# A change to a kernel

A Trainium2 kernel in Tile for eight cores. Each change is traced through the code before it is run; then its result is given, and at the end why.

## The inputs

From the reference program:

~~~python
kernel_name = 'mk_decoder_preln_d1_seqx_r8_3c0315'
~~~

The reference program's inputs, by name, type and shape, before any split over the cores:

~~~text
x: bfloat16 [8, 128, 512]
ctx_4096: bfloat16 [8, 128, 512]
L0_attn_W_in: bfloat16 [2048, 512]
L0_attn_conv_w: bfloat16 [1024, 4]
L0_attn_conv_b: bfloat16 [1024]
L0_attn_W_x: bfloat16 [64, 1024]
L0_attn_W_dt: bfloat16 [1024, 32]
L0_attn_b_dt: bfloat16 [1024]
L0_attn_A_log: bfloat16 [1024, 16]
L0_attn_D: bfloat16 [1024]
L0_attn_W_out: bfloat16 [512, 1024]
L0_xattn_Wq: bfloat16 [4096, 512]
L0_xattn_Wk: bfloat16 [1024, 512]
L0_xattn_Wv: bfloat16 [1024, 512]
L0_xattn_Wd: bfloat16 [512, 4096]
L0_ffn_A_w: bfloat16 [512, 512]
L0_ffn_B_w: bfloat16 [512, 512]
L0_ffn_Wq_w: bfloat16 [16, 512]
L0_ffn_keys: bfloat16 [64, 16]
~~~

## The kernel

This version passes the check below.

~~~python
from concourse import mybir
import concourse.bass as bass
from concourse.libnrt import PhysicalAddress, get_dma_mask_from_physical, logical_to_physical_core_id
from concourse.masks import make_identity
AF = mybir.ActivationFunctionType
ALU = mybir.AluOpType
AX = mybir.AxisListType
BF = mybir.dt.bfloat16
F32 = mybir.dt.float32
PSUM = bass.MemoryType.PSUM
NEG = -1.0e30
GM = 3
SC_ = 128.0 ** -0.5
T = 128
CORES = ("core_a", "core_b", "hbm")
def input_shard_spec():
    return {"x": (CORES, None, None), "ctx_4096": (CORES, None, None)}
def kernel(tc, ins, outs):
    nc = tc.nc
    with tc.tile_pool(name="const", bufs=1) as cp, tc.tile_pool(name="accp", bufs=1, space=PSUM) as accp:
        _body(tc, nc, ins, outs, cp, accp)
def pairs(ap, n):
    return ap.unsqueeze(2).to_broadcast([128, n, 64, 2])
def _body(tc, nc, ins, outs, cp, accp):
    V, S, G, PE = nc.vector, nc.scalar, nc.gpsimd, nc.tensor
    SY = nc.sync
    p1_pool = tc.tile_pool(name="phase1", bufs=1)
    p1 = p1_pool.__enter__()
    ET = mybir.EngineType
    sched = tc.manual_schedule(engines={ET.PE, ET.Activation, ET.DVE, ET.Pool})
    sched.__enter__()
    x_in = cp.tile([T, 512], BF, name="x_in")
    SY.dma_start(x_in[:], ins["x"][0])
    w_in = p1.tile([128, 4, 2048], BF, name="w_in")
    def load_win(j):
        SY.dma_start_transpose(w_in[:, :, j * 512:(j + 1) * 512], ins["L0_attn_W_in"][j * 512:(j + 1) * 512, :])
    cb8 = p1.tile([8, 128], BF, name="cb8")
    S.dma_start(cb8[:], ins["L0_attn_conv_b"].rearrange("(b p) -> b p", p=128))
    cw8 = p1.tile([8, 128, 4], BF, name="cw8")
    S.dma_start(cw8[:], ins["L0_attn_conv_w"].rearrange("(b p) k -> b p k", p=128))
    wdt = p1.tile([128, 8, 32], BF, name="wdt")
    S.dma_start(wdt[:], ins["L0_attn_W_dt"].rearrange("(p j) r -> p j r", j=8))
    load_win(0)
    load_win(1)
    al = p1.tile([128, 8, 16], BF, name="al")
    SY.dma_start(al[:], ins["L0_attn_A_log"].rearrange("(b p) n -> p b n", p=128))
    wx = p1.tile([128, 8, 64], BF, name="wx")
    SY.dma_start_transpose(wx[:], ins["L0_attn_W_x"][:, :])
    load_win(2)
    wdtT = p1.tile([33, 1024], BF, name="wdtT")
    SY.dma_start(wdtT[32:33, :], ins["L0_attn_b_dt"].rearrange("(o c) -> o c", o=1))
    dsk8 = p1.tile([8, 128], BF, name="dsk8")
    SY.dma_start(dsk8[:], ins["L0_attn_D"].rearrange("(b p) -> b p", p=128))
    load_win(3)
    wr_q = cp.tile([16, 512], BF, name="wr_q")
    keys = cp.tile([64, 16], BF, name="keys")
    ctxT = cp.tile([128, 4, T], BF, name="ctxT")
    SY.dma_start_transpose(ctxT[:], ins["ctx_4096"][0])
    wk = cp.tile([128, 4, 1024], BF, name="wk")
    SY.dma_start_transpose(wk[:], ins["L0_xattn_Wk"][:, :])
    wout = p1.tile([128, 8, 512], BF, name="wout")
    SY.dma_start_transpose(wout[:], ins["L0_attn_W_out"][:, :])
    SY.dma_start(wr_q[:], ins["L0_ffn_Wq_w"][:, :])
    SY.dma_start(keys[:], ins["L0_ffn_keys"][:, :])
    wv = cp.tile([128, 4, 1024], BF, name="wv")
    SY.dma_start_transpose(wv[:], ins["L0_xattn_Wv"][:, :])
    wqn = p1.tile([128, 4 * GM, 512], BF, name="wqn")
    SY.dma_start(wqn[:], ins["L0_xattn_Wq"][0:GM * 512, :].rearrange("(h p) d -> p h d", p=128))
    wq = cp.tile([128, 4, 4096 - GM * 512], BF, name="wq")
    nq = (4096 - GM * 512) // 2
    for i in range(2):
        SY.dma_start_transpose(wq[:, :, i * nq:(i + 1) * nq], ins["L0_xattn_Wq"][GM * 512 + i * nq:GM * 512 + (i + 1) * nq, :])
    wd = cp.tile([128, 32, 512], BF, name="wd")
    for i in range(2):
        SY.dma_start_transpose(wd[:, i * 16:(i + 1) * 16, :], ins["L0_xattn_Wd"][:, i * 2048:(i + 1) * 2048])
    aw = cp.tile([128, 4, 512], BF, name="aw")
    SY.dma_start_transpose(aw[:], ins["L0_ffn_A_w"][:, :])
    bw = cp.tile([128, 4, 512], BF, name="bw")
    SY.dma_start_transpose(bw[:], ins["L0_ffn_B_w"][:, :])
    ident = cp.tile([128, 128], BF, name="ident")
    make_identity(nc, ident[:])
    ident_b = ident[:].rearrange("p (l t) -> p l t", t=2).unsqueeze(1)
    mask = cp.tile([128, 128], BF, name="mask")
    G.memset(mask[:], 0.0)
    G.affine_select(out=mask[:], in_=mask[:], compare_op=ALU.is_ge, fill=NEG, base=0,
                    pattern=[[-1, 128]], channel_multiplier=1)
    oneh = p1.tile([8, 8, 128], BF, name="oneh")
    G.memset(oneh[:], 1.0)
    G.affine_select(out=oneh[:], in_=oneh[:], compare_op=ALU.is_equal, fill=0.0, base=0,
                    pattern=[[-1, 8], [0, 128]], channel_multiplier=1)
    wz = cp.tile([128, 512], BF, name="wz")
    V.memset(wz[:], 0.0)
    nhalf = cp.tile([128, 4], F32, name="nhalf")
    V.memset(nhalf[:], -0.5)
    onesr = cp.tile([1, 128], BF, name="onesr")
    V.memset(onesr[:], 1.0)
    xpad = p1.tile([128, 8, T + 3], BF, name="xpad")
    V.memset(xpad[:, :, 0:3], 0.0)
    tsT = cp.tile([33, T], BF, name="tsT")
    V.memset(tsT[32:33, :], 1.0)
    epsr = cp.tile([1, 1], BF, name="epsr")
    V.memset(epsr[:], (32 * 1e-6) ** 0.5)
    dA = []
    for i in range(6):
        t = p1.tile([128, 4, T], F32, name=f"dA{i}")
        V.memset(t[:, :, 0:1], 0.0)
        dA.append(t)
    def layernorm_T(srcs, dstT, psA, psB, tag, gain=1.0, scaled=True):
        st = cp.tile([T, 12], F32, name=f"st_{tag}")
        mv = cp.tile([T, 2], F32, name=f"mv_{tag}")
        ve = cp.tile([T, 1], F32, name=f"ve_{tag}")
        rs = cp.tile([T, 1], F32, name=f"rs_{tag}")
        nb = cp.tile([T, 1], F32, name=f"nb_{tag}")
        xa = cp.tile([T, 256], BF, name=f"xa_{tag}")
        xb = cp.tile([T, 256], BF, name=f"xb_{tag}")
        V.bn_stats(st[:, 0:6], srcs[0])
        V.bn_stats(st[:, 6:12], srcs[1])
        V.bn_aggr(mv[:], st[:])
        if scaled:
            V.tensor_scalar(ve[:], mv[:, 1:2], 1e-5, None, op0=ALU.add)
            G.tensor_tensor(rs[:], ve[:], nhalf[:, 0:1], op=ALU.pow)
            V.scalar_tensor_tensor(nb[:], mv[:, 0:1], -1.0, rs[:], op0=ALU.mult, op1=ALU.mult)
            S.activation(xb[:], srcs[1], AF.Identity, bias=nb[:], scale=rs[:])
            V.tensor_scalar(xa[:], srcs[0], mv[:, 0:1], rs[:], op0=ALU.subtract, op1=ALU.mult)
        else:
            V.tensor_scalar(nb[:], mv[:, 0:1], -1.0, None, op0=ALU.mult)
            S.activation(xb[:], srcs[1], AF.Identity, bias=nb[:])
            V.tensor_scalar(xa[:], srcs[0], mv[:, 0:1], None, op0=ALU.subtract)
            V.tensor_scalar(ve[:], mv[:, 1:2], 1e-5, None, op0=ALU.add)
            G.tensor_tensor(rs[:], ve[:], nhalf[:, 0:1], op=ALU.pow)
        for x_, ps in ((xa, psA), (xb, psB)):
            for k in range(2):
                PE.transpose(ps[:, k, :], x_[:, k * 128:(k + 1) * 128], ident[:])
        V.tensor_scalar(dstT[:, 0:2, :], psA[:], gain, None, op0=ALU.mult)
        S.mul(dstT[:, 2:4, :], psB[:], gain)
        return rs
    def warm(ps, n):
        for _ in range(n):
            PE.matmul(ps, wz[:, 0:128], wz[:], start=True, stop=True)
    u = p1.tile([128, 8, T], BF, name="u")
    sg = p1.tile([128, 8, T], BF, name="sg")
    uT = p1.tile([T, 8, 128], BF, name="uT")
    xnT = p1.tile([128, 4, T], BF, name="xnT")
    dB = p1.tile([T, 16, T], BF, name="dB")
    Cbc = p1.tile([128, 16, T], BF, name="Cbc")
    negA = cp.tile([128, 8, 16], F32, name="negA")
    diag_cw = p1.tile([128, 32, 128], BF, name="diag_cw")
    diag_D = p1.tile([128, 8, 128], BF, name="diag_D")
    KT = cp.tile([128, 8, T], BF, name="KT")
    VV = cp.tile([T, 8, 128], BF, name="VV")
    QK = cp.tile([128, GM, 4, 4, T], BF, name="QK")
    wrT = cp.tile([128, 4, 64], BF, name="wrT")
    th = p1.tile([128, 4, T], BF, name="th")
    dtu = p1.tile([128, 8, T], BF, name="dtu")
    bankA = accp.tile([T, 512], F32, name="bankA")
    bankB = accp.tile([T, 512], F32, name="bankB")
    acc = [bankA[:, 0:256], bankB[:, 0:256]]
    def acc_mm(lhsT, rhs, start=False, stop=False):
        for j in range(2):
            PE.matmul(acc[j], lhsT, rhs[:, j * 256:(j + 1) * 256], start=start, stop=stop, skip_group_check=True)
    dt_pool = tc.tile_pool(name="dtp", bufs=1, space=PSUM)
    dtp = dt_pool.__enter__()
    dtPs = [dtp.tile([128, 4, T], F32, name=f"dtP{j}") for j in range(2)]
    wp_pool = tc.tile_pool(name="wp", bufs=3, space=PSUM)
    wpp = wp_pool.__enter__()
    pp = ptp = wpp
    if True:
        warm(bankA[:], 8)
        for h in range(2):
            PE.matmul(dtPs[h][:], cb8[:], oneh[:, h * 4:(h + 1) * 4, :], start=True, stop=False, skip_group_check=True)
        trA = ptp.tile([128, 2, T], BF, name="trA", tag="w")
        trB = ptp.tile([128, 2, T], BF, name="trB", tag="w")
        layernorm_T([x_in[:, 0:256], x_in[:, 256:512]], xnT, trA, trB, "a")
        prs = []
        def proj(h):
            pr = pp.tile([128, 4, T], F32, name="pr", tag="w")
            for b in range(4):
                for k in range(4):
                    c = (h * 4 + b) * 128
                    PE.matmul(pr[:, b, :], w_in[:, k, c:c + 128], xnT[:, k, :], start=(k == 0), stop=(k == 3))
            prs.append(pr)
        cst = ptp.tile([128, 4, 8], BF, name="cst", tag="w")
        for k in range(4):
            PE.transpose(cst[:, k, :], cw8[:, :, k], ident[0:8, 0:8])
        cw2 = p1.tile([128, 8, 4, 2], BF, name="cw2")
        V.tensor_copy(cw2[:], cst[:].rearrange("p k b -> p b k").unsqueeze(3).to_broadcast([128, 8, 4, 2]))
        cw2f = cw2[:].rearrange("p b k t -> p (b k) t")
        proj(0)
        def diag_build(h):
            V.tensor_tensor(diag_cw[:, h * 16:(h + 1) * 16, :].rearrange("p n (l t) -> p n l t", t=2),
                            ident_b.to_broadcast([128, 16, 64, 2]), pairs(cw2f[:, h * 16:(h + 1) * 16, :], 16), op=ALU.mult)
        diag_build(0)
        S.copy(xpad[:, 0:4, 3:], prs[0][:])
        trw = ptp.tile([32, 8, 128], BF, name="trw", tag="w")
        for j in range(8):
            PE.transpose(trw[:, j, :], wdt[:, j, :], ident[:])
        proj(1)
        diag_build(1)
        V.tensor_copy(xpad[:, 4:8, 3:], prs[1][:])
        G.tensor_scalar(negA[:], al[:], 80.0, None, op0=ALU.min)
        S.activation(negA[:], negA[:], AF.Exp)
        S.preload_act_table(AF.Silu)
        G.tensor_scalar(negA[:], negA[:], -1.0, None, op0=ALU.mult)
        V.tensor_copy(wdtT[0:32, :].rearrange("r (p j) -> r j p", j=8), trw[:])
        for h in range(2):
            pc = dtPs[h]
            for b in range(4):
                bb = h * 4 + b
                for j in range(4):
                    PE.matmul(pc[:, b, :], diag_cw[:, bb * 4 + j, :], xpad[:, bb, j:j + T], start=False,
                              stop=(b == 3 and j == 3), skip_group_check=True)
            S.activation(u[:, h * 4:(h + 1) * 4, :], pc[:], AF.Silu)
        pgs = []
        def gate(h, lo=0, hi=4):
            if lo == 0:
                pgs.append(dtPs[0] if h else pp.tile([128, 4, T], F32, name="pg", tag="w"))
            pg = pgs[h]
            for b in range(lo, hi):
                for k in range(4):
                    c = 1024 + (h * 4 + b) * 128
                    PE.matmul(pg[:, b, :], w_in[:, k, c:c + 128], xnT[:, k, :], start=(k == 0), stop=(k == 3))
        gate(0, 0, 2)
        sp = ptp.tile([T, 33], F32, name="sp", tag="w")
        PE.matmul(sp[:, 32:33], onesr[:], epsr[:], start=True, stop=True)
        for b in range(8):
            PE.matmul(sp[:, 0:32], u[:, b, :], wx[:, b, 0:32], start=(b == 0), stop=(b == 7))
        s4 = cp.tile([T, 4], F32, name="s4")
        r4 = cp.tile([T, 4], F32, name="r4")
        sq = cp.tile([T, 40], BF, name="sq")
        S.activation(sq[:, 0:33], sp[:, 0:33], AF.Square, scale=32.0 ** -0.5, accum_out=s4[:, 0:1])
        G.tensor_tensor(r4[:, 0:1], s4[:, 0:1], nhalf[:, 0:1], op=ALU.pow)
        sbc = ptp.tile([T, 32], F32, name="sbc", tag="w")
        for b in range(8):
            PE.matmul(sbc[:], u[:, b, :], wx[:, b, 32:64], start=(b == 0), stop=(b == 7))
        S.activation(sq[:, 0:16], sbc[:, 0:16], AF.Square, scale=0.25, accum_out=s4[:, 1:2])
        S.activation(sq[:, 16:32], sbc[:, 16:32], AF.Square, scale=0.25, accum_out=s4[:, 2:3])
        gate(0, 2, 4)
        S.activation(sg[:, 0:4, :], pgs[0][:], AF.Silu)
        V.tensor_scalar(s4[:, 1:3], s4[:, 1:3], 1e-6, None, op0=ALU.add)
        G.tensor_tensor(r4[:, 1:3], s4[:, 1:3], nhalf[:, 1:3], op=ALU.pow)
        tsn = cp.tile([T, 32], BF, name="tsn")
        V.tensor_scalar(tsn[:], sp[:, 0:32], r4[:, 0:1], None, op0=ALU.mult)
        S.preload_act_table(AF.Softplus)
        warm(bankA[:], 2)
        trt = ptp.tile([32, T], BF, name="trt", tag="w")
        PE.transpose(trt[:], tsn[:], ident[:])
        warm(bankA[:], 1)
        V.tensor_copy(tsT[0:32, :], trt[:])
        for b in range(8):
            PE.matmul(dtPs[b // 4][:, b % 4, :], wdtT[:, b * 128:(b + 1) * 128], tsT[:], start=True, stop=True)
        Bn2 = cp.tile([T, 16, 2], BF, name="Bn2")
        V.tensor_scalar(Bn2[:], sbc[:, 0:16].unsqueeze(2).to_broadcast([T, 16, 2]), r4[:, 1:2], None, op0=ALU.mult)
        Cn = cp.tile([T, 16], BF, name="Cn")
        V.tensor_scalar(Cn[:], sbc[:, 16:32], r4[:, 2:3], None, op0=ALU.mult)
        for h in range(2):
            S.activation(dtPs[h][:], dtPs[h][:], AF.Softplus)
        S.preload_act_table(AF.Exp)
    def dbuild(h):
        (G if h else V).tensor_tensor(dB[:, h * 8:(h + 1) * 8, :].rearrange("p n (l t) -> p n l t", t=2),
                        ident_b.to_broadcast([128, 8, 64, 2]), pairs(Bn2[:, h * 8:(h + 1) * 8, :], 8), op=ALU.mult)
    pcbs = {}
    def cbc_mm(q):
        if q < 2:
            pcb = wpp.tile([128, 4, T], F32, name="pcb", tag="w")
        else:
            pcb = (bankA if q == 2 else bankB)[:].rearrange("p (n t) -> p n t", n=4)
        for n in range(4):
            PE.matmul(pcb[:, n, :], Cn[:, q * 4 + n:q * 4 + n + 1].to_broadcast([T, 128]), ident[:], start=True, stop=True)
        pcbs[q] = pcb[:] if q < 2 else pcb
    def cbc_evac(q):
        (V.tensor_copy if q < 2 else S.copy)(Cbc[:, q * 4:(q + 1) * 4, :], pcbs.pop(q))
    trus = {}
    def dtu_mul(h):
        V.tensor_tensor(dtu[:, h * 4:h * 4 + 4, :], dtPs[h][:], u[:, h * 4:h * 4 + 4, :], op=ALU.mult)
    def dtu_tr(h):
        tru = wpp.tile([128, 4, T], BF, name="tru", tag="w")
        for b in range(4):
            PE.transpose(tru[:, b, :], dtu[:, h * 4 + b, :], ident[:])
        trus[h] = tru
    def dtu_evac(h):
        (S.copy if h else V.tensor_copy)(uT[:, h * 4:h * 4 + 4, :], trus.pop(h)[:])
    with tc.tile_pool(name="yp", bufs=1, space=PSUM) as ypp, tc.tile_pool(name="hs", bufs=3) as hp:
        ybank = ypp.tile([128, 4, T], F32, name="ybank")
        ws, hhs, pds, ys = {}, {}, {}, {}
        def W(s):
            b, q = divmod(s, 4)
            w = wpp.tile([128, 4, T], F32, name="w", tag="w")
            for _ in range(1 if s < 2 or s in (16, 21, 23) or s >= 25 else 2):
                PE.matmul(w[:], uT[:, b, :], dB[:, q * 4:(q + 1) * 4, :], start=True, stop=True)
            ws[s] = w
        def E(s):
            b, q = divmod(s, 4)
            for n in range(4):
                S.activation(dA[s % 6][:, n, 1:], dtPs[b // 4][:, b % 4, 1:], AF.Exp, scale=negA[:, b, q * 4 + n:q * 4 + n + 1])
        def SC(s):
            if s % 2 == 0:
                hhs[s // 2] = hp.tile([128, 8, T], BF, name="hh")
                pds[s // 2] = hp.tile([128, 8, T], BF, name="pd")
            o = hhs[s // 2][:, (s % 2) * 4:(s % 2) * 4 + 4, :]
            V.tensor_tensor_scan(o.rearrange("p n l -> p (n l)"), dA[s % 6][:].rearrange("p n l -> p (n l)"),
                                 ws.pop(s)[:].rearrange("p n l -> p (n l)"), 0.0, ALU.mult, ALU.add)
        def PM(eng, h, lo, hi):
            c = (h % 2) * 8
            eng.tensor_tensor(pds[h][:, lo:hi, :], hhs[h][:, lo:hi, :], Cbc[:, c + lo:c + hi, :], op=ALU.mult)
        def Y(h):
            b = h // 2
            if h % 2 == 0:
                ys[b] = ybank[:, b % 4, :]
                PE.matmul(ys[b], diag_D[:, b, :], u[:, b, :], start=True, stop=False)
            for n in range(8):
                PE.matmul(ys[b], ident[:], pds[h][:, n, :], start=False, stop=(h % 2 == 1 and n == 7))
        def YG(b):
            yg = hp.tile([128, T], BF, name="yg")
            if b < 4:
                V.tensor_tensor(yg[:], ys.pop(b), sg[:, b, :], op=ALU.mult)
            else:
                V.scalar_tensor_tensor(yg[:], ys.pop(b), 0.5, sg[:, b, :], op0=ALU.mult, op1=ALU.mult)
            acc_mm(yg[:], wout[:, b, :], stop=(b == 7))
        kps = {}
        def kv_mm(j):
            kp = dtPs[0]
            if j < 2:
                for g in range(4):
                    for k in range(4):
                        c = (j * 4 + g) * 128
                        PE.matmul(kp[:, g, :], wk[:, k, c:c + 128], ctxT[:, k, :], start=(k == 0), stop=(k == 3))
            else:
                for k in range(4):
                    PE.matmul(kp[:], ctxT[:, k, :], wv[:, k, (j - 2) * 512:(j - 1) * 512], start=(k == 0), stop=(k == 3))
            kps[j] = kp
        def kv_evac(j):
            dst = KT if j < 2 else VV
            S.copy(dst[:, (j % 2) * 4:(j % 2) * 4 + 4, :], kps.pop(j)[:])
        mps = {}
        def qk_mm(m):
            mp = wpp.tile([128, 4, T], F32, name="mp", tag="w") if 7 <= m < 10 else dtPs[m % 2]
            for k in range(4):
                PE.matmul(mp[:, k, :], wqn[:, m, k * 128:(k + 1) * 128], KT[:, m // 4, :], start=True, stop=True)
            mps[m] = mp
        def qk_evac(m):
            S.mul(QK[:, m // 4, :, m % 4, :], mps.pop(m)[:], SC_)
        dbuild(0)
        dbuild(1)
        cbc_mm(0)
        cbc_mm(1)
        cbc_evac(0)
        dtu_mul(0)
        dtu_tr(0)
        cbc_mm(2)
        cbc_mm(3)
        cbc_evac(1)
        dtu_evac(0)
        W(0)
        dtu_mul(1)
        W(1)
        E(0)
        E(1)
        csd = wpp.tile([128, 8], BF, name="csd", tag="w")
        PE.transpose(csd[:], dsk8[:], ident[0:8, 0:8])
        dsk2 = cp.tile([128, 8, 2], BF, name="dsk2")
        E(2)
        E(3)
        mw = {27: (0,), 28: (1, 2), 29: (3, 4), 30: (5,), 31: (6,)}
        for s in range(32):
            if s + 2 < 32:
                W(s + 2)
            if s + 4 < 32:
                E(s + 4)
            SC(s)
            if s == 5:
                acc_mm(ident[:], x_in[:], start=True)
            if s == 0:
                V.tensor_copy(dsk2[:], csd[:].unsqueeze(2).to_broadcast([128, 8, 2]))
                G.tensor_tensor(diag_D[:].rearrange("p n (l t) -> p n l t", t=2), ident_b.to_broadcast([128, 8, 64, 2]),
                                pairs(dsk2[:], 8), op=ALU.mult)
                cbc_evac(2)
            if s == 1:
                cbc_evac(3)
            if s == 7:
                dtu_tr(1)
            if s == 9:
                dtu_evac(1)
            if s == 14:
                gate(1)
            if s == 16:
                S.activation(th[:], pgs[1][:], AF.Tanh, scale=0.5)
            if s == 18:
                V.scalar_tensor_tensor(sg[:, 4:8, :], th[:], 1.0, pgs[1][:], op0=ALU.add, op1=ALU.mult)
            if s in (19, 21, 23, 25):
                kv_mm((s - 19) // 2)
            if s in (20, 22, 24, 27):
                kv_evac((s - 20) // 2)
            if (s % 4 == 3 and 4 < s < 31) or s == 30:
                YG((s + 1) // 4 - 2 if s < 30 else 6)
            if s % 2 == 1:
                h = s // 2
                if h < 15:
                    PM(G, h, 0, 8)
                if h >= 1:
                    Y(h - 1)
            for m in mw.get(s, ()):
                qk_mm(m)
                qk_evac(m)
        PM(V, 15, 0, 4)
        PM(V, 15, 4, 8)
        Y(15)
        for m in (7, 8):
            qk_mm(m)
            qk_evac(m)
        YG(7)
        qk_mm(9)
        qk_evac(9)
        qk_mm(10)
        qk_mm(11)
    wp_pool.__exit__(None, None, None)
    p1_pool.__exit__(None, None, None)
    p2_pool = tc.tile_pool(name="phase2", bufs=1)
    p2 = p2_pool.__enter__()
    fin = [p2.tile([T, 256], BF, name=f"fin{j}") for j in range(2)]
    every = [p2.tile([T, 7, 256], BF, name=f"every{j}") for j in range(2)]
    x2T = p2.tile([128, 4, T], BF, name="x2T")
    with tc.tile_pool(name="s_p", bufs=2, space=PSUM) as spp, \
            tc.tile_pool(name="t_p", bufs=1, space=PSUM) as tpp, tc.tile_pool(name="o_p", bufs=1, space=PSUM) as oopp, \
            tc.tile_pool(name="as", bufs=3, reuse_waits="tile") as ap:
        wps = spp.tile([128, 4, T], F32, name="wps", tag="sp_")
        warm(wps[:].rearrange("p a b -> p (a b)"), 2)
        tr2a = tpp.tile([128, 2, T], BF, name="tr2a", tag="t")
        tr2b = oopp.tile([128, 2, T], BF, name="tr2b", tag="oP")
        rs2 = layernorm_T(acc, x2T, tr2a, tr2b, "b", scaled=False)
        nrs2 = p2.tile([T, 1], F32, name="nrs2")
        V.tensor_scalar(nrs2[:], rs2[:], -1.0, None, op0=ALU.mult)
        qk_evac(10)
        qk_evac(11)
        for j in range(2):
            G.memset(every[j][:].bitcast(F32), 0.0)
        cc_cm = tc.collective(replica_groups=[list(range(8))], shared_outs=[every[0][:], every[1][:]], sems=2)
        cc = cc_cm.__enter__()
        qps = {}
        qTs, sps, Ps, sms, Pns, pTs, oTs, nss, nms = {}, {}, {}, {}, {}, {}, {}, {}, {}
        def S1(g, lo=0, hi=4):
            qp = dtPs[(g + 1) % 2]
            for h in range(lo, hi):
                c = ((g - GM) * 4 + h) * 128
                for k in range(4):
                    PE.matmul(qp[:, h, :], wq[:, k, c:c + 128], x2T[:, k, :], start=(k == 0), stop=(k == 3))
            qps[g] = qp
        def QT(g):
            qTs[g] = ap.tile([128, 4, T], BF, name="qT", bufs=4)
            V.tensor_scalar(qTs[g][:], qps.pop(g)[:], SC_, None, op0=ALU.mult)
        def S2(g):
            sp_ = spp.tile([T, 4, T], F32, name="sp_", tag="sp_")
            if g < GM:
                for k in range(4):
                    PE.matmul(sp_[:].rearrange("p h k -> p (h k)"), x2T[:, k, :], QK[:, g, k].rearrange("p h k -> p (h k)"), start=(k == 0), stop=(k == 3))
                sps[g] = sp_
                return
            q = qTs.pop(g)
            for h in range(4):
                PE.matmul(sp_[:, h, :], q[:, h, :], KT[:, g, :], start=True, stop=True)
            sps[g] = sp_
        def SM(g):
            sp_ = sps.pop(g)
            nm = ap.tile([T, 4], F32, name="nm")
            ns = nss[g] = ap.tile([T, 4, T], F32, name="ns")
            nms[g] = nm
            for h in range(4):
                V.tensor_tensor_reduce(ns[:, h, :], sp_[:, h, :], mask[:], nrs2[:], 3.0e38, ALU.add, ALU.min, nm[:, h:h + 1])
        def SE(g, lo=0, hi=4):
            ns, nm = nss[g], nms[g]
            if lo == 0:
                Ps[g] = ap.tile([T, 4, T], BF, name="P")
                sms[g] = ap.tile([T, 4], F32, name="sm")
            for h in range(lo, hi):
                S.activation(Ps[g][:, h, :], ns[:, h, :], AF.Exp, bias=nm[:, h:h + 1], scale=-1.0, accum_out=sms[g][:, h:h + 1])
        def NR(g):
            rc = ap.tile([T, 4, 2], BF, name="rc")
            with nc.allow_low_precision("softmax weights are rounded to bf16"):
                V.reciprocal(rc[:], sms.pop(g)[:].unsqueeze(2).to_broadcast([T, 4, 2]))
            Pns[g] = ap.tile([T, 4, T], BF, name="Pn")
            (G if g in NRP else V).tensor_tensor(Pns[g][:].rearrange("p n (l t) -> p n l t", t=2), Ps.pop(g)[:].rearrange("p n (l t) -> p n l t", t=2),
                            pairs(rc[:], 4), op=ALU.mult)
        def S3(g):
            pTp = tpp.tile([128, 4, T], BF, name="pTp", tag="t")
            Pn = Pns.pop(g)
            for h in range(4):
                PE.transpose(pTp[:, h, :], Pn[:, h, :], ident[:])
            pTs[g] = ap.tile([128, 4, T], BF, name="pT")
            V.tensor_copy(pTs[g][:], pTp[:])
        def S4(g):
            oP = dtPs[g // 4] if g in (3, 5) else oopp.tile([128, 4, T], F32, name="oP", tag="oP")
            PE.matmul(oP[:], VV[:, g, :], pTs.pop(g)[:], start=True, stop=True)
            oTs[g] = ap.tile([128, 4, T], BF, name="oT", bufs=6)
            (V.tensor_copy if g in ODV else S.copy)(oTs[g][:], oP[:])
        def S5(g, lo=0, hi=4):
            oT = oTs[g]
            for j, h in [(j, h) for j in range(2) for h in range(lo, hi)] if g == 7 else [(j, h) for h in range(lo, hi) for j in range(2)]:
                PE.matmul(acc[j], oT[:, h, :], wd[:, g * 4 + h, j * 256:(j + 1) * 256], start=False,
                          stop=(g == 7 and h == 3), skip_group_check=True)
        rw = {}
        def router_w(j):
            if j == 0:
                rw["t"] = spp.tile([16, 64], BF, name="trk", tag="sp_")
                PE.transpose(rw["t"][:], keys[:], ident[0:64, 0:64])
            elif j == 1:
                rw["k"] = p2.tile([16, 64], BF, name="kT")
                S.copy(rw["k"][:], rw["t"][:])
            elif j == 2:
                rw["p"] = spp.tile([128, 4, 64], F32, name="pw", tag="sp_")
                for k in range(4):
                    PE.matmul(rw["p"][:, k, :], wr_q[:, k * 128:(k + 1) * 128], rw["k"][:], start=True, stop=True)
            else:
                S.mul(wrT[:], rw["p"][:], 0.5)
        ODV = (4,)
        NRP = (0, 1, 2)
        LSE = (3, 4)
        S2(0)
        S2(1)
        for i in range(8):
            if i >= 2:
                NR(i - 2)
            SM(i)
            if i not in LSE:
                SE(i)
            if 1 <= i < 6:
                QT(i + 2)
            if 1 <= i < 7:
                S2(i + 1)
            if i >= 5:
                S5(i - 5, 2, 4)
            if i >= 3:
                S4(i - 3)
            if i in LSE:
                SE(i)
            if i == 3:
                S1(6, 0, 2)
            if 4 <= i < 7:
                S5(i - 4, 0, 2)
            if i == 4:
                S1(7, 0, 2)
            if i >= 2:
                S3(i - 2)
            if i + GM < 8:
                S1(i + GM, 2 * (i in (3, 4)))
        router_w(0)
        router_w(1)
        NR(6)
        S5(3)
        S5(4, 0, 2)
        S4(5)
        router_w(2)
        S3(6)
        NR(7)
        S5(4, 2, 4)
        S4(6)
        S5(5, 0, 2)
        S3(7)
        S5(5, 2, 4)
        S5(6, 0, 1)
        S4(7)
        S5(6, 1, 4)
        router_w(3)
        S5(7)
    dt_pool.__exit__(None, None, None)
    with tc.tile_pool(name="f_p", bufs=1, space=PSUM) as fp:
        x3T = p2.tile([128, 4, T], BF, name="x3T")
        tr3a = fp.tile([128, 2, T], BF, name="tr3a", tag="ta")
        tr3b = fp.tile([128, 2, T], BF, name="tr3b", tag="tb")
        zps = [fp.tile([T, 32, 8], F32, name=f"zp{j}") for j in range(2)]
        wps = fp.tile([T, 512], F32, name="wps", tag="wps")
        warm(wps[:], 5)
        rs3 = layernorm_T(acc, x3T, tr3a, tr3b, "c", gain=2.0, scaled=False)
        rp = fp.tile([T, 64], F32, name="rp", tag="rp")
        for k in range(4):
            PE.matmul(rp[:], x3T[:, k, :], wrT[:, k, :], start=(k == 0), stop=(k == 3))
        for j in range(2):
            for k in range(4):
                PE.matmul(zps[j][:].rearrange("p e r -> p (e r)"), x3T[:, k, :], aw[:, k, j * 256:(j + 1) * 256], start=(k == 0), stop=(k == 3))
        warm(wps[:], 3)
        m8 = p2.tile([T, 8], F32, name="m8")
        V.max(m8[:], rp[:])
        s1 = p2.tile([T, 64], F32, name="s1")
        V.match_replace(s1[:], m8[:], rp[:], -3.0e38)
        nmx = p2.tile([T, 1], F32, name="nmx")
        V.tensor_scalar(nmx[:], m8[:, 0:1], -1.0, rs3[:], op0=ALU.mult, op1=ALU.mult)
        ex = p2.tile([T, 64], F32, name="ex")
        S.activation(ex[:], rp[:], AF.Exp, bias=nmx[:], scale=rs3[:])
        zs = [p2.tile([T, 32, 8], BF, name=f"zs{j}") for j in range(2)]
        for j in range(2):
            S.activation(zs[j][:], zps[j][:], AF.Identity, scale=rs3[:])
        m8b = p2.tile([T, 8], F32, name="m8b")
        V.max(m8b[:], s1[:])
        s2 = p2.tile([T, 64], F32, name="s2")
        V.match_replace(s2[:], m8b[:], s1[:], -3.0e38)
        gt = p2.tile([T, 64, 2], BF, name="gt")
        den = p2.tile([T, 1], F32, name="den")
        V.scalar_tensor_tensor(gt[:], s2[:].unsqueeze(2).to_broadcast([T, 64, 2]), -3.0e38,
                               ex[:].unsqueeze(2).to_broadcast([T, 64, 2]), op0=ALU.is_le, op1=ALU.mult, accum_out=den[:])
        rd = p2.tile([T, 1], F32, name="rd")
        V.reciprocal(rd[:], den[:])
        diag_r = p2.tile([T, T], BF, name="diag_r")
        zg = p2.tile([T, 64, 8], BF, name="zg")
        zgf = zg[:].rearrange("p e r -> p (e r)")
        tr4s = [fp.tile([128, T], F32, name=f"tr4{j}", tag=t) for j, t in enumerate(("ta", "tb", "rp", "wps"))]
        zT = p2.tile([128, 4, T], BF, name="zT")
        for j in range(2):
            V.tensor_tensor(zg[:, j * 32:(j + 1) * 32, :].rearrange("p e (r t) -> p e r t", t=2),
                            zs[j][:].rearrange("p e (r t) -> p e r t", t=2),
                            gt[:, j * 32:(j + 1) * 32, :].unsqueeze(2).to_broadcast([T, 32, 4, 2]), op=ALU.mult)
            if j == 0:
                V.tensor_scalar(diag_r[:], ident[:], rd[:], 2.0, op0=ALU.mult, op1=ALU.mult)
            for k in range(2):
                c = (2 * j + k) * 128
                PE.matmul(tr4s[2 * j + k][:], zgf[:, c:c + 128], diag_r[:], start=True, stop=True)
        for k in range(4):
            (S.copy if k % 2 else V.tensor_copy)(zT[:, k, :], tr4s[k][:])
        for j in range(2):
            for k in range(4):
                PE.matmul(acc[j], zT[:, k, :], bw[:, k, j * 256:(j + 1) * 256], start=False, stop=(k == 3), skip_group_check=True)
            (S.copy if j == 0 else V.tensor_copy)(fin[j][:], acc[j])
    for arm in tc.SwitchCoreId([ET.Pool]):
        rank = arm.logical % 8
        root = logical_to_physical_core_id(arm.logical - rank, arm.node_id_4)
        to = PhysicalAddress.from_phys(root, node_id=arm.node_id_4)
        if rank:
            for j in range(2):
                cc.remote_dma(every[j][:, rank - 1, :], fin[j][:], remote_sem=cc.sems[j], pid=to.pnc, routing_id=to.rid,
                              dma_engine_mask=get_dma_mask_from_physical(arm.pa.phys, root))
        else:
            cc.wait_entry_barrier(synchronizes=[every[0][:], every[1][:]])
            n = sum(bin(get_dma_mask_from_physical(logical_to_physical_core_id(arm.logical + r, arm.node_id_4), root)).count("1")
                    for r in range(1, 8))
            for j in range(2):
                cc.wait_inc(cc.sems[j], n, acquire=[every[j][:]])
    cc_cm.__exit__(None, None, None)
    sched.__exit__(None, None, None)
    for j in range(2):
        SY.dma_start(out=outs[0][0, :, j * 256:(j + 1) * 256], in_=fin[j][:])
    for j in range(2):
        SY.dma_start(out=outs[0][1:8, :, j * 256:(j + 1) * 256].rearrange("r p f -> p r f"), in_=every[j][:])
    p2_pool.__exit__(None, None, None)
~~~

## The check

Each version is built for the chip and then run in the instruction-level simulator with its race detector on. The run must end, and the outputs must be finite and agree with the reference within bounds. A version can fail by a data race, a semaphore race, a deadlock, NaN or inf, wrong values, a read of memory that it has not written, or a refusal by the build. The simulator fills memory that was never written with NaN and refuses most reads of bytes that still belong to an earlier tile. Tile gives a tile its slot at its first write; tiles of one tag take their slots in the order in which the code first writes them, while other ready work may be reordered; a deadlock over slots is found when the kernel is built.

## Change 1, to the kernel above

~~~diff
--- before.py
+++ after.py
@@ -333,7 +333,7 @@
             S.copy(dst[:, (j % 2) * 4:(j % 2) * 4 + 4, :], kps.pop(j)[:])
         mps = {}
         def qk_mm(m):
-            mp = wpp.tile([128, 4, T], F32, name="mp", tag="w") if 7 <= m < 10 else dtPs[m % 2]
+            mp = wpp.tile([128, 4, T], F32, name="mp", tag="w") if 7 <= m < 9 else dtPs[m % 2]
             for k in range(4):
                 PE.matmul(mp[:, k, :], wqn[:, m, k * 128:(k + 1) * 128], KT[:, m // 4, :], start=True, stop=True)
             mps[m] = mp
@@ -360,7 +360,7 @@
         dsk2 = cp.tile([128, 8, 2], BF, name="dsk2")
         E(2)
         E(3)
-        mw = {27: (0,), 28: (1, 2), 29: (3, 4), 30: (5,), 31: (6,)}
+        mw = {27: (0,), 28: (1, 2), 29: (3, 4), 30: (5,)}
         for s in range(32):
             if s + 2 < 32:
                 W(s + 2)
@@ -404,14 +404,14 @@
         PM(V, 15, 0, 4)
         PM(V, 15, 4, 8)
         Y(15)
-        for m in (7, 8):
+        for m in (6, 7):
             qk_mm(m)
             qk_evac(m)
         YG(7)
+        qk_mm(8)
+        qk_evac(8)
         qk_mm(9)
-        qk_evac(9)
         qk_mm(10)
-        qk_mm(11)
     wp_pool.__exit__(None, None, None)
     p1_pool.__exit__(None, None, None)
     p2_pool = tc.tile_pool(name="phase2", bufs=1)
@@ -429,8 +429,8 @@
         rs2 = layernorm_T(acc, x2T, tr2a, tr2b, "b", scaled=False)
         nrs2 = p2.tile([T, 1], F32, name="nrs2")
         V.tensor_scalar(nrs2[:], rs2[:], -1.0, None, op0=ALU.mult)
+        qk_evac(9)
         qk_evac(10)
-        qk_evac(11)
         for j in range(2):
             G.memset(every[j][:].bitcast(F32), 0.0)
         cc_cm = tc.collective(replica_groups=[list(range(8))], shared_outs=[every[0][:], every[1][:]], sems=2)
@@ -514,6 +514,8 @@
         NRP = (0, 1, 2)
         LSE = (3, 4)
         S2(0)
+        qk_mm(11)
+        qk_evac(11)
         S2(1)
         for i in range(8):
             if i >= 2:
~~~

### Trace

1. The hunks in order.
 - `qk_mm`: `7 <= m < 10` becomes `< 9`, so m=9 moves from tag "w" to `dtPs[1]`.
 - `mw`: entry 31, m=6, is dropped.
 - Tail: m=6,7 before `YG(7)`, then 8 with its evacuation, then matmuls 9 and 10.
 - Phase 2: evacuations 9 and 10 replace 10 and 11.
 - After `S2(0)`: `qk_mm(11)` and `qk_evac(11)` are added, touching `wqn`, `KT`, `dtPs[1]` and `QK[:, 2, :, 3, :]`.

2. Which bank does each m take? m=0..6 alternate `dtPs[0]`, `dtPs[1]`; 7 and 8 take "w" slots; 9 takes `dtPs[1]`, 10 `dtPs[0]`, 11 `dtPs[1]`. The last user of `dtPs[1]` before 9 is m=5, evacuated at s=30. The last user of `dtPs[0]` before 10 is m=6, evacuated in the tail. `E(31)`, the last exponent read of `dtPs[1]`, is issued at s=27, before `qk_mm(1)` at s=28. Each tile is one 2 KiB bank, 4*128*4 bytes, and Tile orders the tile's write after its read.

3. Does the "w" tag still turn over with three slots? The last `W(31)` is written at s=29 and consumed by `SC(31)`. The tail writes only two further "w" tiles, 7 and 8, each followed at once by its evacuation. That is one tile fewer than before, so `wp_pool` gains no pressure.

4. Do 9 and 10, pending across the pool exits, lose their PSUM? They sit in `dtPs`, owned by `dt_pool`, which closes only at `dt_pool.__exit__` after `S5(7)`. `qk_evac(9)` and `qk_evac(10)` pop the keys that were set. `warm(wps...)` uses its own pool. This place is sound.

5. Is `dtPs[1]` free at m=11 and afterwards? `qk_evac(9)` reads it earlier. `S1(3)` at i=0 takes `dtPs[(3+1)%2]`, bank 0, after `qk_evac(10)`. `S1(4)` at i=1 takes `dtPs[1]`, after `qk_evac(11)`. The matmuls of 11 use `start=True, stop=True` on disjoint 128-column slices, so nothing depends on a lasting accumulation bit.

6. Is `QK[:, 2, :, 3, :]` written before its read? `S2(0)` reads g=0, m=0..3. `S2(1)` reads g=1, m=4..7. `S2(2)`, at i=1, reads m=8..11, after `qk_evac(11)` in the code. `KT` index 11//4=2 was filled by `kv_evac(0)`, and `KT` lives in `cp`.

7. Where does `wqn` live at m=11? It is `wqn = p1.tile([128, 4 * GM, 512], BF, name="wqn")`, in pool "phase1". `p1_pool.__exit__(None, None, None)` runs before `p2_pool.__enter__()`. Earlier, every `qk_mm` came before that exit, 11 included. Now `PE.matmul(mp[:, k, :], wqn[:, m, ...` with m=11 is traced after the exit, inside phase 2. The read concerns a tile whose pool has given its space back. `KT`, `wq`, `wd` and `wk` are in `cp`; only `wqn` is not.

8. How does that end? A tile's release depends on all its accessors, so `wqn` can be released only after `qk_mm(11)`. The phase-2 tiles take the space of phase 1: `x2T` is `p2.tile([128, 4, T]...)`. PE is in `manual_schedule`, so its code order holds: `S2(0)` precedes `qk_mm(11)`. `S2(0)` reads `x2T[:, k, :]`, as its stationary operand, and before that `x2T` must get its first write. If phase 2 waits for phase 1 as a whole, then: `x2T` waits for the release of `wqn`; that release waits for `qk_mm(11)`; that waits for `S2(0)`; that waits for `x2T`. This is a closed cycle.

9. Could a wait by bytes open the cycle? Ahead of `wqn` in phase 1 lie `w_in` 16 KiB, `wout` 8 KiB and about 5 KiB of small tiles, so it starts near 29 KiB. `x2T`, behind `fin` and `every`, would lie at 8 to 9 KiB from the same base, clear of `wqn`. Pn, near 28 to 31 KiB, is written first at i=2, after `qk_mm(11)`. So the cycle needs release at pool granularity; the printed lines do not show which applies. If release is instead fixed at the exit, the read meets memory no longer owned, a G or an H.

10. Weighing: banks, keys and `QK` order close. The late `wqn` read outlives its pool and sits behind a phase-2 consumer on PE. A cycle found at build is the forecast, with a refused stale read next; a pass needs byte-wise release with the address still honoured.

Verdict before the run: it deadlocks (chance of passing: 10 in 100).

### Result

The version deadlocked.

~~~text
concourse.bass_interp.DeadlockException: Deadlock detected!
Core 0, ins I-1041, BassTilePoolBoundary (release boundary of pool phase1) from kernel.py::416 deadlocked waiting for instruction I-1102, InstMatmult from kernel.py::338 to complete in instruction I-1041
Core 0, ins I-1041, BassTilePoolBoundary (release boundary of pool phase1) from kernel.py::416 deadlocked waiting for instruction I-1104, InstMatmult from kernel.py::338 to complete in instruction I-1041
Core 0, ins I-1041, BassTilePoolBoundary (release boundary of pool phase1) from kernel.py::416 deadlocked waiting for instruction I-2738, BassTileRelease from test.py::544 to start in instruction I-1041
Core 0, ins I-1042, BassTilePoolBoundary (alloc boundary of pool phase2) from kernel.py::418 deadlocked waiting for instruction I-1041, BassTilePoolBoundary (release boundary of pool phase1) from kernel.py::416 to complete in instruction I-1042
Core 0, ins I-1059, BassTilePoolBoundary (alloc boundary of pool as) from kernel.py::424 deadlocked waiting for instruction I-1041, BassTilePoolBoundary (release boundary of pool phase1) from kernel.py::416 to start in instruction I-1059
Core 0, ins I-1086, InstTensorScalarPtr from kernel.py::134 deadlocked waiting for instruction I-1042, BassTilePoolBoundary (alloc boundary of pool phase2) from kernel.py::418 to complete in 
~~~

## Trying a fix

Steps 7 and 8 found it. I-1041, phase1's release boundary, waits for matmuls I-1102 and I-1104; I-1042, phase2's alloc boundary, waits for I-1041. Of the late matmul's operands only `wqn` is in `p1`; placing it in `cp` keeps `qk_mm(11)` behind `S2(0)`.

~~~diff
--- before.py
+++ after.py
@@ -65,5 +65,5 @@
     wv = cp.tile([128, 4, 1024], BF, name="wv")
     SY.dma_start_transpose(wv[:], ins["L0_xattn_Wv"][:, :])
-    wqn = p1.tile([128, 4 * GM, 512], BF, name="wqn")
+    wqn = cp.tile([128, 4 * GM, 512], BF, name="wqn")
     SY.dma_start(wqn[:], ins["L0_xattn_Wq"][0:GM * 512, :].rearrange("(h p) d -> p h d", p=128))
     wq = cp.tile([128, 4, 4096 - GM * 512], BF, name="wq")
~~~

With `wqn` in `cp`, nothing traced after the exit holds phase1. The 12 KiB per partition moves between pools, so phase 1 stays near 201 KiB; phase 2, which now also carries it, stays near 155 KiB, under about 208. Bank order on `dtPs[1]` is evacuation 9, matmul 11, evacuation 11, then `S1(4)`, and `S2(2)` reads `QK` later. The remaining risk is a fault the deadlock hid; a pass is likely. Chance of passing: 91 in 100.

The patched version passed the check.

The run confirms that the late `wqn` read closed the cycle; the patched version was not run on a chip. The patch cures the fault and keeps the change whole. It gives up 12 KiB per partition, which `wqn` now holds through phase 2. Tracing `qk_evac(9)` and `qk_mm(11)` before the exit of `p1_pool` would also break the cycle, but gives up the matmul's place behind `S2(0)`.

## Why change 1 failed

The deciding rule, seen in the message for `phase2`: a pool opened on released space without `reuse_waits="tile"` waits for the earlier pool's boundary as a whole, and that boundary waits for every late user. Before the change every `qk_mm` was traced ahead of `p1_pool.__exit__(None, None, None)`, so no user of `wqn` stood behind a reader of a `p2` tile in the tensor engine's fixed order.

On a chip. The build stops while the instructions are being ordered, so no program exists and nothing reaches a chip.

The trace in hindsight. The forecast was right, and by the true cause, which steps 7 and 8 found.

Step 7 has one false statement: "a tile whose pool has given its space back". The space had not been given back, since the release boundary of phase1 was still waiting for the late matmuls.

Step 9 left open whether release works by pool or by bytes, and its addresses assumed tiles packed in code order. The wait of one boundary for the other settles this for `phase2` as pool by pool, so the offset of `x2T` decides nothing. The same wait removes the stale-read alternative that step 10 ranked next.

The bank and order checks of steps 2 to 6 agree with the code on recount, and the patched version keeps those lines and passes.

To carry over. When an instruction is moved past a pool's exit, check the pool of every tile it reads or writes. If one is in the closed pool, check whether the instruction stands, by its engine's code order or through the data it waits for, behind one that needs a tile of a pool opened on that space.
